# A change to a kernel

A Trainium2 kernel in raw Bass. Each change is traced through the code before it is run; then its result is given, and at the end why.

## The inputs

From the reference program:

~~~python
kernel_name = 'mk_gnn_resnorm_d4_gnn_r32_1283e8'
~~~

The reference program's inputs, by name, type and shape:

~~~text
x: float32 [50000, 128]
src: int32 [25000]
dst: int32 [25000]
edge_attr_16: float32 [25000, 16]
edge_type_8: int32 [25000]
edge_weight: float32 [25000]
edge_weight1: float32 [25000, 1]
L0_gnn_Wl0: float32 [128, 128]
L0_gnn_bl0: float32 [128]
L0_gnn_Wr0: float32 [128, 128]
L0_gnn_Wl1: float32 [128, 128]
L0_gnn_bl1: float32 [128]
L0_gnn_Wr1: float32 [128, 128]
L0_gnn_Wl2: float32 [128, 128]
L0_gnn_bl2: float32 [128]
L0_gnn_Wr2: float32 [128, 128]
L1_gnn_bond_W: float32 [16, 128]
L1_gnn_bond_b: float32 [128]
L1_gnn_eps: float32 [1]
L1_gnn_W1: float32 [128, 256]
L1_gnn_b1: float32 [256]
L1_gnn_W2: float32 [256, 128]
L1_gnn_b2: float32 [128]
L2_gnn_t: float32 [128]
L2_gnn_W1: float32 [128, 128]
L2_gnn_b1: float32 [128]
L2_gnn_g1: float32 [128]
L2_gnn_be1: float32 [128]
L2_gnn_W2: float32 [128, 128]
L2_gnn_b2: float32 [128]
L2_gnn_g2: float32 [128]
L2_gnn_be2: float32 [128]
L2_gnn_Wt: float32 [128, 128]
L2_gnn_bt: float32 [128]
L3_gnn_W1: float32 [8, 128, 128]
L3_gnn_loop_w1: float32 [128, 128]
L3_gnn_b1: float32 [128]
L3_gnn_W2: float32 [8, 128, 128]
L3_gnn_loop_w2: float32 [128, 128]
L3_gnn_b2: float32 [128]
~~~

## The kernel

This version passes the check below. Parts that the changes do not touch are left out, as marked.

~~~python
from contextlib import ExitStack
import concourse.bass as bass
from concourse import mybir
F32 = mybir.dt.float32
F16 = mybir.dt.float16
I32 = mybir.dt.int32
U16 = mybir.dt.uint16
ALU = mybir.AluOpType
ACT = mybir.ActivationFunctionType
AX = mybir.AxisListType
P = 128
N, E, D = 50000, 25000, 128
TILES = -(-E // P)
LAST = E - (TILES - 1) * P
BATCH = 7
BATCHES = TILES // BATCH
RING = 4
HALF = 512
PAIR = 2 * HALF
ROWS = HALF // P
LW = 3
NPAIR = -(-N // PAIR)
NHALF = 2 * NPAIR
BLOCKS = PAIR // P
TOP = N - PAIR
EVERY = 3
GROUP = 2
MORE = 2
REL = 8
DE = 16
HT = TILES // 2
GROUPS = -(-TILES // GROUP)
TURNS = BATCHES // RING
EPS = 1e-5
assert TILES % BATCH == 0 and BATCHES % RING == 0 and TILES % 2 == 0
SAGE, GIN, GCN, RGCN = "sage", "gin", "gcn", "rgcn"
class Round:
    def __init__(self, kind, layer, source, out, res=None, relu=False, norm=False):
        self.kind, self.layer, self.source, self.out = kind, layer, source, out
# ... lines 40 to 43 left out
class StepSemaphores:
    PAIRS = ("loaded", "put", "feature_stored", "residual", "scaled_stored", "dinv_loaded")
    NAMES = ("taken", "high", "low", "every", "out", "feature", "rows", "rows_copied", "turned", "turn_copied", "agg",
             "bn", "var", "std", "rstd", "moved", "normed", "copied", "turned_edges", "masked_done", "masked_used",
             "hidden_made", "hidden_done", "scaled", "emb_done", "emb_used", "gelu_done", "weighed_edges",
             "gain_step", "gained", "bn2", "var2", "std2", "rstd2", "moved2", "normed2", "sum_made")
    def __init__(self, shared, totals, part, rel):
# ... lines 51 to 57 left out
        self.loaded, self.stored = pair("loaded", 16 * NPAIR), pair("put", 16 * NPAIR)
        self.batch_in = one("taken", 0 if rel else BATCHES + gin)
        self.hi_done = one("high", (1 + rel) * BATCHES)
        self.lo_done = one("low", (1 + rel) * BATCHES)
        self.every_ready = one("every", NHALF)
        self.out_done = one("out", NHALF)
        self.feature_done = one("feature", NHALF)
        self.rows_done = one("rows", NHALF)
# ... lines 66 to 68 left out
        self.agg_done = one("agg", NHALF, rows and not rel)
        self.feature_stored = pair("feature_stored", 16 * NPAIR, not last)
        self.scaled_stored = pair("scaled_stored", 16 * NPAIR, gin)
        self.scaled = one("scaled", NPAIR, gin or part == 4)
        self.dinv_loaded = pair("dinv_loaded", 16 * NPAIR, gcn)
        self.gain_step, self.gained = one("gain_step", NPAIR, gcn), one("gained", NPAIR, gcn)
        self.bn2, self.var2, self.std2 = one("bn2", NPAIR, two), one("var2", NPAIR, two), one("std2", NPAIR, two)
        self.rstd2, self.moved2, self.normed2 = one("rstd2", NPAIR, two), one("moved2", NPAIR, two), one("normed2", NPAIR, two)
# ... lines 77 to 79 left out
        self.emb_done = one("emb_done", 2 * BATCHES + 2, gin)
        self.emb_used = one("emb_used", 2 * BATCHES + 4, gin)
        self.gelu_done = one("gelu_done", BATCHES + 1, gin)
        self.weighed = one("weighed_edges", BATCHES + 1, gin)
        self.res_loaded = pair("residual", 16 * NPAIR, last and part != 4)
        self.bn_done = one("bn", NHALF, last)
        self.var_done = one("var", NPAIR, last)
        self.std_done = one("std", NPAIR, last)
        self.rstd_done = one("rstd", NPAIR, last)
        self.moved = one("moved", NPAIR, last)
        self.normed = one("normed", NPAIR, last)
        self.copied = one("copied", BATCHES, rel)
        self.et_done = one("turned_edges", 2 * (BATCHES + 1), rel)
        self.masked_done = one("masked_done", 2 * REL * BATCHES, rel)
        self.masked_used = one("masked_used", REL * (2 * BATCHES + 1), rel)
class RoundSemaphores:
    def __init__(self, weights_in, weights_before, oh_ready, oh_used):
        self.weights_in, self.weights_before = weights_in, weights_before
        self.oh_ready, self.oh_used = oh_ready, oh_used
ROUNDS = [
    Round(SAGE, 0, "x", "s1", relu=True),
    Round(SAGE, 1, "s1", "s2", relu=True),
    Round(SAGE, 2, "s2", "x1", res="x", norm=True),
# ... lines 103 to 109 left out
def part_of(rd):
    return {(SAGE, 0): 0, (SAGE, 1): 1, (SAGE, 2): 2, (RGCN, 1): 0, (RGCN, 2): 2, (GIN, 0): 3, (GCN, 1): 4, (GCN, 2): 5}[rd.kind, rd.layer]
def build_gnn(nc, A, out_ap, rounds=ROUNDS):
    ctx = ExitStack()
    with ctx:
# ... lines 115 to 118 left out
        def sem(name):
            return ctx.enter_context(nc.semaphore(name))
        def flat(ap):
            return ap.rearrange("p a d -> p (a d)")
        dram = {"x": A["x"], "out": out_ap}
        feature = [nc.dram_tensor(f"feature{k}", (NHALF, P, HALF), F32, kind="Internal").ap() for k in range(2)]
        list2_dram = nc.dram_tensor("list2_scratch", (NHALF + 1, LW), U16, kind="Internal").ap()
        for name in ("s1", "s2", "x1", "x2", "x3"):
            dram[name] = nc.dram_tensor(f"node_{name}", (N, D), F32, kind="Internal").ap()
        type_dram = nc.dram_tensor("type_scratch", (BATCHES, BATCH * P), F16, kind="Internal").ap()
        dinv_dram = nc.dram_tensor("dinv_scratch", (NHALF, HALF), F32, kind="Internal").ap()
        raw = sb("raw", [P, RING * BATCH, D])
        msg = sb("msg", [P, TILES, 2 * D], F16)
        edge_v = sb("edge_v", [P, BATCH, D])
        attr_now = sb("attr_now", [P, P])
# ... lines 134 to 137 left out
        type_in = sb("type_in", [P, RING, BATCH * P], F16)
# ... lines 139 to 163 left out
        bond = sb("bond", [P, BATCH, D])
# ... lines 165 to 174 left out
        odd_i = agg_t[:, 1, 0:2 * NPAIR + 2].bitcast(I32)
# ... lines 176 to 189 left out
        before, diag = (edge_v[:, k, :] for k in range(2))
# ... lines 191 to 194 left out
        tile_no, odd_f = flat(v[:, 2:4, :])[:, 0:TILES], flat(v[:, 4:6, :])[:, 0:2 * NPAIR + 2]
# ... lines 196 to 221 left out
        QUARTERS = ((0, 4), (4, BATCH))
# ... lines 223 to 234 left out
        pads_set = sem("pads_set")
        edges_in = sem("edges_in")
        iotas = sem("iotas")
        dve_prep = sem("dve_prep")
        prep_to_pe = sem("prep_to_pe")
        pe_prep = sem("pe_prep")
        rows_ready = sem("rows_ready")
        rows_stored = sem("rows_stored")
        dinv_turned, dinv_copied, dinv_stored = sem("dinv_turned"), sem("dinv_copied"), sem("dinv_stored")
        lists_in = sem("lists_in")
        types_ready = sem("types_ready")
        types_stored = sem("types_stored")
        inv_ready = sem("inv_ready")
        passed = sem("passed")
        gathered = [sem(f"gathered{q}") for q in range(RING)]
        deg_ready, deg_root = sem("deg_ready"), sem("deg_root")
        const_pe, const_used, constants = sem("const_pe"), sem("const_used"), sem("constants")
        constants_of = {3: 1, 4: 2, 5: 3}
        per_batch = [BATCH + (rd.kind in (GIN, RGCN)) for rd in rounds]
        landed_before = [TURNS * sum(per_batch[:r]) for r in range(len(rounds))]
        def round_weights(rd):
            def rep(name):
                return A[name].partition_broadcast(P)
            if rd.kind == GIN:
                out = [(w[:, q, :], A["L1_gnn_W1"][:, q * D:(q + 1) * D]) for q in range(2)]
# ... lines 260 to 268 stand in the diff
                out = [(w[:, 0, :], A[f"L2_gnn_W{k}"]), (bias[:, :], rep(f"L2_gnn_b{k}")),
                       (gain[:, :], rep(f"L2_gnn_g{k}")), (shift[:, :], rep(f"L2_gnn_be{k}"))]
                if k == 1:
                    out += [(w[:, 1, :], A["L2_gnn_Wt"]), (t_col[:, :], A["L2_gnn_t"].rearrange("(p o) -> p o", o=1)),
                            (bt[:, :], rep("L2_gnn_bt"))]
                return out
            k = rd.layer
            return [(w[:, 0:REL, :], A[f"L3_gnn_W{k}"].rearrange("r i o -> i r o")),
                    (w[:, REL, :], A[f"L3_gnn_loop_w{k}"]), (bias[:, 0:1], A[f"L3_gnn_b{k}"].rearrange("(p o) -> p o", o=1))]
        sage_weights = [(w[:, j, :], A[f"L0_gnn_{name}"]) for j, name in enumerate(
# ... lines 279 to 284 stand in the diff
        S = [StepSemaphores(shared, totals, part_of(rd), rd.kind == RGCN) for rd in rounds]
        weights_in = sem("weights_in")
        weights_of = [16 * len(round_weights(rd)) if rd.kind != SAGE else 0 for rd in rounds]
        R = [RoundSemaphores(weights_in, sum(weights_of[:r]), sem(f"oh_ready{r}"), sem(f"oh_used{r}"))
# ... lines 289 to 294 stand in the diff
            return nc.values_load_multi_w_load_instructions(
                entries, engines=[kind], min_val=0, max_val=(1 << 16) - 1,
                skip_runtime_bounds_check_because="unsigned entries that the setup computes and clamps")[1]
        def batch_range(e0, e1):
            return e0.with_bounds(min_val=0, max_val=BATCHES), e1.with_bounds(min_val=0, max_val=BATCHES)
        def items_of(t0, i0, i1):
            return t0.with_bounds(min_val=0, max_val=TILES - EVERY), i0, i1
        def tile_of(t0, i0, i, j):
            return (t0 + (i - i0) * GROUP + (EVERY + j)).with_bounds(min_val=0, max_val=TILES - 1)
        def ring_place(i, j):
            return ((i % MORE) * GROUP + (2 * EVERY + j)).with_bounds(
                min_val=2 * EVERY, max_val=2 * EVERY + MORE * GROUP - 1)
        def each_batch(eng, e0, e1, body):
            with eng.If(e0 < e1):
                with eng.Fori(e0, e1) as e:
                    body(e.with_bounds(min_val=0, max_val=BATCHES - 1))
        def wait_apart(eng, semaphore, value):
            if isinstance(semaphore, Counted):
                semaphore, value = semaphore.semaphore, value + semaphore.base
            eng.wait_ge(semaphore, value)
            eng.sem_inc(passed, 1)
# ... lines 316 to 318 left out
        def half_of(it, a):
            return (0 if isinstance(it, int) and it == NPAIR - 1 else it * (-PAIR) + TOP) + a * HALF
# ... lines 321 to 330 left out
        def wait(eng, counted, value):
            if not isinstance(value, int) or value > 0:
                eng.wait_ge(counted.semaphore, value + counted.base)
        def run_steps(eng, step, end=NPAIR - 1, begin=2, extra=1):
            for it in range(begin):
                step(it)
            with eng.Fori(begin, end) as it:
                step(it)
            for it in range(end, NPAIR + extra):
                step(it)
        def all_stored(eng, r):
            for counted_ in S[r].stored + (S[r].scaled_stored if rounds[r].kind == GIN else []):
                wait(eng, counted_, 16 * NPAIR)
        def pair_list(eng, kind, row):
            i0, t0, e0, i1, t1, e1, i2 = unsigned(lists2[0:1, bass.ds(row * LW, 2 * LW + 1)], kind)
            return batch_range(e0, e1), (items_of(t0, i0, i1), items_of(t1, i1, i2))
        def single_list(eng, kind, row):
            i0, t0, e0, i1 = unsigned(lists2[0:1, bass.ds(row * LW, LW + 1)], kind)
            return items_of(t0, i0, i1)
        def wide_list(eng, kind, row):
            i0, t0, e0, i1, t1, same_e, i2, t2, e1 = unsigned(lists2[0:1, bass.ds(row * LW, 3 * LW)], kind)
            return batch_range(e0, e1), (items_of(t0, i0, i1), items_of(t1, i1, i2))
        def batch_list(eng, kind, it):
            e0, i0, t0, e1 = unsigned(lists2[0:1, bass.ds((it * 2 + 2) * LW + 2, LW + 1)], kind)
            return batch_range(e0, e1)
# ... lines 356 to 363 stand in the diff
        def _(sp):
            sp.wait_ge(pads_set, 1)
            for name, buf in edge_arrays:
                sp.dma_start(buf[:, :], A[name]).then_inc(edges_in, 16)
            flat_dst = A["dst_flat"]
            sp.dma_start(dst_rows[:, 0, :], flat_dst[0:HT * P].rearrange("(p e) -> p e", e=P)).then_inc(edges_in, 16)
# ... lines 370 to 380 left out
            def sage(r, rd, k):
                q = S[r]
                features = feature[0 if k != 2 or rd.kind == RGCN else 1]
                source_rows, res_rows = dram["x" if k in (1, 2) else rd.source], dram[rd.res or "x"]
                def load(it, a):
                    if not exists(it):
                        return
                    wait(sp, q.out_done if k else q.turned, it * 2 + (a - 1))
# ... lines 389 to 392 left out
                    if k >= 4:
                        wait(sp, q.feature_done, it * 2 + (a - 1))
                        sp.dma_start(dinv_row[:, a, :], dinv_dram[bass.ds(it * 2 + a, 1), :].partition_broadcast(P)
# ... lines 396 to 404 left out
                def store_scaled(it):
                    if not exists(it):
                        return
                    for a in range(2):
                        if isinstance(it, int) and it == NPAIR - 1:
                            wait(sp, q.scaled_stored[a], 16 * it)
                    wait(sp, q.scaled, it + 1)
                    for a in range(2):
                        sp.dma_start(half_rows(dram["s1"], it, a), half_buf(u, a)).then_inc(q.scaled_stored[a].semaphore, 16)
                def store_feature(it, a):
# ... lines 415 to 423 stand in the diff
                    wait(sp, q.rows_copied, it * 2 + (a + 1))
                    sp.dma_start(half_rows(dram[f"s{k + 1}"], it, a), half_buf(o, a)).then_inc(q.stored[a].semaphore, 16)
# ... lines 426 to 431 stand in the diff
                    wait(sp, q.scaled if k == 4 else q.normed2 if k == 5 else q.normed, it + 1)
                    for a in range(2):
                        sp.dma_start(half_rows(dram[rd.out], it, a), half_buf(o, a)).then_inc(q.stored[a].semaphore, 16)
                def step(it):
                    load(it + 1, 0)
                    if k == 3:
# ... lines 438 to 453 left out
                    elif k == 1:
# ... lines 455 to 460 left out
                    elif k == 1:
                        store_feature(it, 1)
                        store_table(it, 0)
                    else:
                        store_rows(it - 1)
                if k >= 4:
# ... lines 467 to 472 stand in the diff
                run_steps(sp, step, NPAIR - 2, begin=3 if k >= 4 else 2, extra=2 if k >= 4 else 1)
                if k == 3:
                    store_scaled(NPAIR - 1)
                if k < 2:
                    for a in range(2):
                        wait(sp, q.feature_stored[a], 16 * NPAIR)
            for dst_ap, src_ap in sage_weights:
                sp.dma_start(dst_ap, src_ap).then_inc(sage_weights_in, 16)
            for r, rd in enumerate(rounds):
                s = R[r]
                if r:
                    all_stored(sp, r - 1)
# ... lines 485 to 492 stand in the diff
        def _(pool):
            nc.gpsimd.iota(col_i[:, :], pattern=[[1, ROWS], [ROWS, P]], base=0, channel_multiplier=0).then_inc(iotas, 1)
            nc.gpsimd.iota(lane_i[:, :], pattern=[[1, 2 * P]], base=0, channel_multiplier=0).then_inc(iotas, 1)
            nc.gpsimd.iota(odd_i[:, :], pattern=[[2, NPAIR + 1], [0, 2]], base=-1, channel_multiplier=0).then_inc(iotas, 1)
            nc.gpsimd.iota(row_i[:, :], pattern=[[0, 1]], base=0, channel_multiplier=1).then_inc(iotas, 1)
            nc.gpsimd.iota(base_i[:, :], pattern=[[-PAIR, NPAIR], [HALF, 2]], base=TOP,
                           channel_multiplier=0).then_inc(iotas, 1)
            pool.wait_ge(edges_in, 16 * edge_loads)
            def gather_batch(r, src_d, e):
                for j in range(BATCH):
                    t = e * BATCH + j
                    nc.gpsimd.indirect_dma_start(
                        out=raw[:, (e % RING) * BATCH + j, :], out_offset=None, in_=src_d,
                        in_offset=bass.IndirectOffsetOnAxis(ap=src_i[:, t:t + 1], axis=0),
# ... lines 507 to 515 stand in the diff
                    if e >= RING:
                        wait(pool, q.emb_used, 2 * (e - RING + 1) + 2)
                    gather_batch(r, src_d, e)
                def hand_over(e):
                    if e < BATCHES:
                        pool.wait_ge(gathered[e % RING], 16 * (per_batch[r] * (e // RING + 1) + landed_before[r]))
                    pool.sem_inc(q.batch_in.semaphore, 1)
                def weigh(e):
                    wait(pool, q.gelu_done, e + 1)
                    at = min(e, BATCHES - 1) * BATCH
# ... lines 526 to 532 stand in the diff
                for e in range(BATCHES + 1):
                    weigh(e)
                    if e + 1 < BATCHES:
                        attributes(e + 1)
                    if e + 2 < BATCHES:
                        gather(e + 2)
                    if e < BATCHES:
                        hand_over(e + 1)
            def sage(r, src_d, rel, weight):
                q = S[r]
                if rel:
                    pool.wait_ge(types_stored, 16)
                def hand_over(e):
                    slot = e % RING
                    pool.wait_ge(gathered[slot], 16 * (per_batch[r] * (e // RING + 1) + landed_before[r]))
                    if rel:
                        wait(pool, q.et_done, 2 * e + 2)
                        nc.gpsimd.tensor_copy(edge_v[:, :, :], raw[:, slot * BATCH:(slot + 1) * BATCH, :]
                                              ).then_inc(q.copied.semaphore, 1)
                        return
                    if e == 0 and r == 0:
                        pool.wait_ge(inv_ready, 1)
                    mine = raw[:, slot * BATCH:(slot + 1) * BATCH, :]
                    share = weight[:, e * BATCH:(e + 1) * BATCH].unsqueeze(2).to_broadcast([P, BATCH, D])
                    nc.gpsimd.tensor_tensor(mine, mine, share, ALU.mult).then_inc(q.batch_in.semaphore, 1)
                for e in range(BATCHES):
                    if e >= RING:
                        wait(pool, q.copied if rel else q.lo_done, e - RING + 1)
                    gather_batch(r, src_d, e)
                    if rel:
                        if e >= RING:
# ... lines 564 to 582 stand in the diff
            PT = mybir.EngineType.Activation
            act.wait_ge(lists_in, 16)
            act.wait_ge(sage_weights_in, 16 * len(sage_weights))
            def sage(r, k, rel):
                q = S[r]
                def gelu(e):
                    wait_apart(act, q.emb_used, 2 * e + 4)
                    nc.scalar.activation(flat(edge_v[:, :, :]), flat(edge_v[:, :, :]), ACT.Gelu
                                         ).then_inc(q.gelu_done.semaphore, 1)
                def batch(e):
                    if k == 3:
                        wait_apart(act, q.weighed, e + 1)
                        nc.scalar.activation(msg[:, bass.ds(e * BATCH, BATCH), 0:D], edge_v[:, :, :], ACT.Copy
# ... lines 596 to 598 left out
                    if not rel:
                        wait_apart(act, q.batch_in, e + 1)
                    if rel:
                        for part, (j0, j1) in enumerate(QUARTERS):
                            wait_apart(act, q.masked_used, e * (2 * REL) + (REL * (part + 2)))
                            nc.scalar.activation(
                                msg[:, bass.ds(e * BATCH + j0, j1 - j0), 0:D],
# ... lines 606 to 608 left out
                    nc.scalar.activation(msg[:, bass.ds(e * BATCH, BATCH), 0:D],
                                         raw[:, bass.ds((e % RING) * BATCH, BATCH), :], ACT.Copy).then_inc(q.hi_done.semaphore, 1)
                def batches(it):
                    if exists(it + 1):
                        each_batch(act, *batch_list(act, PT, it), batch)
                def turn_copy(it, a):
# ... lines 615 to 617 left out
                    wait(act, q.out_done, it * 2 + (a - 1))
                    nc.scalar.activation(h_t[:, a, :], p_tr[:, :], ACT.Copy).then_inc(q.turn_copied.semaphore, 1)
                def sums_out(it, a):
                    if not exists(it):
                        return
                    wait(act, q.out_done, it * 2 + (a + 1))
                    wait(act, q.hidden_made, it * 4 + (2 * a - 2))
                    nc.scalar.activation(agg_t[:, a, :], p_agg[:, a, :], ACT.Copy).then_inc(q.feature_done.semaphore, 1)
                def hidden(it, a):
                    if not exists(it):
                        return
                    wait(act, q.rows_done, it * 2 + (a - 1))
# ... lines 630 to 633 left out
                def feature_out(it, a):
                    if not exists(it):
                        return
                    wait(act, q.out_done, it * 2 + (a + 1))
                    wait(act, q.rows_done, it * 2 + (a - 1))
                    if k < 2:
                        wait(act, q.feature_stored[a], it * 16)
                    nc.scalar.activation(half_buf(u, a), (p_agg if k or rel else p_dense)[:, a, :],
                                         ACT.Relu if k < 2 else ACT.Identity,
                                         bias=bias[:, 0:1] if rel else sage_bias[:, k:k + 1]
                                         ).then_inc(q.feature_done.semaphore, 1)
                def table_out(it, a):
                    if not exists(it):
                        return
                    wait(act, q.rows_done, it * 2 + (a + 1))
                    wait(act, q.stored[a], it * 16)
                    nc.scalar.activation(half_buf(o, a), (p_dense if rel else p_wide)[:, a, :], ACT.Copy).then_inc(q.rows_copied.semaphore, 1)
# ... lines 651 to 670 left out
                def relu_out(it, a):
                    if exists(it):
                        wait_apart(act, q.rows_done, it * 2 + (a + 1))
                        nc.scalar.activation(flat(v_ring[:, bass.ds((it % 2) * BLOCKS + 4 * a, 4), :]), p_dense[:, a, :], ACT.Relu
                                             ).then_inc(q.rows_copied.semaphore, 1)
                def normalise_rows(it):
# ... lines 677 to 679 left out
                    wait(act, q.scaled if k == 4 else q.gained, it)
# ... lines 681 to 685 left out
                def scale_rows(it):
                    if not exists(it):
                        return
                    wait(act, q.gained, it + 1)
# ... lines 690 to 705 left out
                    for a in range(2):
                        wait(act, q.stored[a], it * 16)
                    for b in range(BLOCKS):
                        last = nc.scalar.activation(o[:, b, :], total[:, b, :], ACT.Identity,
                                                    bias=nmr[1][:, b:b + 1], scale=rstd[1][:, b:b + 1])
                    last.then_inc(q.normed2.semaphore, 1)
# ... lines 712 to 724 stand in the diff
                        return
                    if k == 0:
                        turn_copy(it, 1)
                        feature_out(it, 0)
                        table_out(it - 1, 1)
                        turn_copy(it + 1, 0)
                        feature_out(it, 1)
                        table_out(it, 0)
                    elif k == 1:
# ... lines 734 to 737 left out
                    elif k == 3:
# ... lines 739 to 752 left out
                early_batches(act, PT, batch)
                if k == 0:
                    turn_copy(0, 0)
                elif k == 3:
                    sums_out(0, 0)
                elif k < 3:
                    feature_out(0, 0)
                run_steps(act, step, begin=3 if k >= 4 else 2, extra=2 if k >= 4 else 1)
            for r, rd in enumerate(rounds):
                s = R[r]
                if rd.kind == SAGE:
                    sage(r, rd.layer, False)
                    if rd.layer == 2:
# ... lines 766 to 768 left out
                act.wait_ge(s.weights_in, weights_of[r] + s.weights_before)
                sage(r, part_of(rd), rd.kind == RGCN)
        @block.tensor
        def _(pe):
            PT = mybir.EngineType.PE
# ... lines 774 to 808 left out
            def sage(r, k, rel):
                q, rounds_s = S[r], R[r]
# ... lines 811 to 820 left out
                if rel:
                    pe.sem_inc(q.et_done.semaphore, 2)
                    pe.sem_inc(q.masked_used.semaphore, REL)
                into = p_dense if rel else p_wide
                def embed(e):
                    wait_apart(pe, q.batch_in, e + 1)
                    for part, (j0, j1) in enumerate(QUARTERS):
                        wait_apart(pe, q.emb_used, 2 * e + (part + 1))
                        nc.tensor.matmul(embedded[part][:, 0:(j1 - j0) * D], attr_now[0:BATCH * DE + 1, :],
                                         flat(bond[0:BATCH * DE + 1, j0:j1, :]), start=True, stop=True
                                         ).then_inc(q.emb_done.semaphore, 1)
                def batch(e):
# ... lines 833 to 836 left out
                    if not is_zero(e):
                        wait_apart(pe, q.lo_done, e * 2)
# ... lines 839 to 851 left out
                def item(a, t, slot, first):
                    oh = tile_ap(onehot, slot)
                    if k == 2 and not rel:
# ... lines 855 to 862 left out
                def items(it, a, these):
                    t0, i0, i1 = these
                    wait(pe, q.feature_done if k or rel else q.agg_done, it * 2 + (a - 1))
                    wait_apart(pe, q.every_ready, it * 2 + (a + 1))
                    for j in range(EVERY):
                        item(a, (t0 + j).with_bounds(min_val=0, max_val=TILES - 1), EVERY * a + j, j == 0)
                    with pe.If(i0 < i1):
                        with pe.Fori(i0, i1) as i:
# ... lines 871 to 874 left out
                def first_half(it, a, these):
                    items(it, a, these)
                    if k >= 3:
# ... lines 878 to 882 left out
                        last.then_inc(q.out_done.semaphore, 1)
                        return
                    if k:
                        wait(pe, q.loaded[a], it * 16 + 16)
                        nc.tensor.matmul(p_agg[:, a, :], w[:, REL if rel else 3 if k == 1 else 5, :], half_buf(h_in, a), start=False,
                                         stop=True, skip_group_check=True).then_inc(q.out_done.semaphore, 1)
# ... lines 889 to 894 left out
                def second_half(it, a):
# ... lines 896 to 898 left out
                    if rel:
                        nc.tensor.matmul(p_agg[:, a, :], w[:, REL, :], h_t[:, a, :], start=False, stop=True,
                                         skip_group_check=True).then_inc(q.out_done.semaphore, 1)
# ... lines 902 to 905 left out
                    nc.tensor.matmul(p_dense[:, a, :], w[:, 0, :], agg_t[:, a, :], start=False, stop=True
                                     ).then_inc(q.out_done.semaphore, 1)
# ... lines 908 to 915 left out
                def biased_rows(it, a):
# ... lines 917 to 925 left out
                    last.then_inc(q.rows_done.semaphore, 1)
                def layer_rows(it, a):
# ... lines 928 to 935 left out
                    last.then_inc(q.rows_done.semaphore, 1)
                def residual_sum(it, a):
                    if not exists(it):
                        return
                    wait(pe, q.gained, it)
# ... lines 941 to 944 left out
                def rows(it, a):
# ... lines 946 to 949 left out
                    for b in range(4):
                        if k < 2 and not rel:
# ... lines 952 to 955 left out
                    last.then_inc(q.rows_done.semaphore, 1)
                def step(it):
                    if exists(it + 1):
                        these, (now, after) = (wide_list if rel or k == 3 else pair_list)(pe, PT, it * 2 + 1)
                    elif exists(it):
                        now = single_list(pe, PT, it * 2 + 1)
                    if k == 3:
                        if exists(it + 1):
                            each_batch(pe, *these, batch)
                        if exists(it):
                            first_half(it, 1, now)
                        hidden(it, 0)
                        biased_rows(it - 1, 1)
                        if exists(it + 1):
                            wait_apart(pe, q.lo_done, these[1])
                            first_half(it + 1, 0, after)
# ... lines 972 to 974 left out
                    if k >= 4:
                        if exists(it):
                            first_half(it, 1, now)
# ... lines 978 to 981 left out
                        if exists(it + 1):
                            first_half(it + 1, 0, after)
                        layer_rows(it, 1)
                        return
                    if rel and exists(it + 1):
                        each_batch(pe, *these, batch)
                    if exists(it):
                        first_half(it, 1, now)
# ... lines 990 to 994 left out
                    if exists(it + 1):
                        if rel:
                            wait_apart(pe, q.lo_done, these[1] * 2)
                        first_half(it + 1, 0, after)
                    if k == 0:
                        second_half(it, 1)
                        rows(it, 0)
# ... lines 1002 to 1011 stand in the diff
                s = R[r]
                if rd.kind == SAGE:
                    sage(r, rd.layer, False)
                    continue
                pe.wait_ge(s.weights_in, weights_of[r] + s.weights_before)
                if rd.kind == GCN and rd.layer == 1:
# ... lines 1018 to 1020 left out
                sage(r, part_of(rd), rd.kind == RGCN)
        @block.vector
        def _(dve):
            PT = mybir.EngineType.DVE
# ... lines 1025 to 1031 left out
            V.memset(bond[:, :, :], 0.0)
            V.memset(attr_now[:, :], 1.0).then_inc(pads_set, 1)
# ... lines 1034 to 1110 left out
            link(V.tensor_scalar(o[g, 1, 0:BATCHES], colf[g, 0:BATCHES], float(BATCH), needed, ALU.mult, ALU.is_lt))
            link(V.tensor_reduce(n_batches[g, :], o[g, 1, 0:BATCHES], AX.X, ALU.add))
            link(V.tensor_scalar(some, rowf[g, :], 1.0 / 3.0, 0.5, ALU.mult, ALU.add))
            link(V.tensor_scalar(some, some, float(BATCHES), None, ALU.min))
            link(V.tensor_tensor(n_batches[g, :], n_batches[g, :], some, ALU.max))
            link(V.tensor_scalar(far, rowf[g, :], float(NHALF - 1), float(BATCHES), ALU.is_equal, ALU.mult))
# ... lines 1117 to 1170 left out
            def sage_round(r, k, rel):
                q, rounds_s = S[r], R[r]
                def embedded_sum(e):
                    wait_apart(dve, q.batch_in, e + 1)
                    for part, (j0, j1) in enumerate(QUARTERS):
                        wait_apart(dve, q.emb_done, 2 * e + (part + 1))
                        V.tensor_tensor(
                            edge_v[:, j0:j1, :], raw[:, bass.ds((e % RING) * BATCH + j0, j1 - j0), :],
                            embedded[part][:, 0:(j1 - j0) * D].rearrange("p (j d) -> p j d", d=D), ALU.add
                            ).then_inc(q.emb_used.semaphore, 1)
                def batch(e):
                    if k == 3:
                        wait_apart(dve, q.hi_done, e + 1)
                        V.tensor_tensor(msg[:, bass.ds(e * BATCH, BATCH), D:2 * D], edge_v[:, :, :],
                                        msg[:, bass.ds(e * BATCH, BATCH), 0:D], ALU.subtract
                                        ).then_inc(q.lo_done.semaphore, 1)
                        wait_apart(dve, q.lo_done, e + 1)
                        embedded_sum(e + 1)
                        return
                    if rel:
# ... lines 1191 to 1200 left out
                        for part, (j0, j1) in enumerate(QUARTERS):
                            wait(dve, q.hi_done, e * 2 + (part + 1))
                            V.tensor_tensor(msg[:, bass.ds(e * BATCH + j0, j1 - j0), D:2 * D],
                                            related[part][:, 0:(j1 - j0) * D].rearrange("p (j d) -> p j d", d=D),
                                            msg[:, bass.ds(e * BATCH + j0, j1 - j0), 0:D], ALU.subtract
                                            ).then_inc(q.lo_done.semaphore, 1)
                        return
                    wait(dve, q.hi_done, e + 1)
                    V.tensor_tensor(msg[:, bass.ds(e * BATCH, BATCH), D:2 * D],
                                    raw[:, bass.ds((e % RING) * BATCH, BATCH), :],
                                    msg[:, bass.ds(e * BATCH, BATCH), 0:D], ALU.subtract).then_inc(q.lo_done.semaphore, 1)
                def onehots(it, a, these):
                    t0, i0, i1 = these
                    def compare(slot, t):
                        return V.tensor_scalar(tile_ap(onehot, slot), iota[:, :], dst_f[:, bass.ds(t, 1)],
                                               negbase[:, bass.ds(it * 2 + a, 1)], ALU.subtract, ALU.is_equal)
                    if k:
                        wait(dve, q.out_done, it * 2 + (a - 1))
                    elif rel:
                        wait(dve, q.turned, it * 2 + (a - 1))
                    for j in range(EVERY):
                        last = compare(EVERY * a + j, (t0 + j).with_bounds(min_val=0, max_val=TILES - 1))
                    last.then_inc(q.every_ready.semaphore, 1)
                    with dve.If(i0 < i1):
                        with dve.Fori(i0, i1) as i:
                            dve.wait_ge(rounds_s.oh_used, i + 1)
                            for j in range(GROUP):
                                last = compare(ring_place(i, j), tile_of(t0, i0, i, j))
                            last.then_inc(rounds_s.oh_ready, 1)
                def sums(it, a):
                    if k or rel or not exists(it):
                        return
                    wait(dve, q.turned, it * 2 + (a + 1))
                    wait(dve, q.out_done, it * 2 + (a - 1))
                    V.tensor_copy(agg_t[:, a, :], p_agg[:, a, :]).then_inc(q.agg_done.semaphore, 1)
                def degrees(it, a):
                    if k != 2 or rel or not exists(it):
                        return
                    wait_apart(dve, q.out_done, it * 2 + (a + 1))
                    V.tensor_reduce(deg[:, bass.ds(it * BLOCKS + 4 * a, 4)],
                                    p_dense[:, a, 0:16].rearrange("p (b c) -> p b c", c=4)[:, :, 0:3], AX.X, ALU.add)
                def add(it, a):
                    if k < 2 or not exists(it):
                        return
                    wait(dve, q.rows_done, it * 2 + (a + 1))
# ... lines 1246 to 1248 left out
                    V.tensor_tensor(v_ring[:, bass.ds((it % 2) * BLOCKS + 4 * a, 4), :],
                                    (p_dense if rel or k == 3 else p_wide)[:, a, :].rearrange("p (b d) -> p b d", d=D),
# ... lines 1251 to 1273 left out
                def scaled_sums(it, a):
                    if not exists(it):
                        return
                    wait(dve, q.out_done, it * 2 + (a + 1))
                    wait(dve, q.dinv_loaded[a], it * 16 + 16)
                    wait(dve, q.rows_done, it * 2 + (a - 1))
# ... lines 1280 to 1283 left out
                def gain_and_shift(it):
# ... lines 1285 to 1289 left out
                    if k == 4:
                        V.tensor_tensor(u[:, :, :], u[:, :, :], wide(bt), ALU.add).then_inc(q.gained.semaphore, 1)
# ... lines 1292 to 1294 left out
                    V.tensor_tensor(total[:, :, :], u[:, :, :], p_wide[:, :, :].rearrange("p a (b d) -> p (a b) d", d=D),
                                    ALU.add).then_inc(q.gained.semaphore, 1)
                    wait_apart(dve, q.gained, it + 1)
# ... lines 1298 to 1314 left out
                def gcn_step(it):
                    if exists(it + 1):
                        these, (now, after) = pair_list(dve, PT, it * 2 + 2)
                        each_batch(dve, *these, batch)
                        onehots(it + 1, 0, now)
# ... lines 1320 to 1322 left out
                    if exists(it + 1):
                        onehots(it + 1, 1, after)
# ... lines 1325 to 1338 left out
                def gin_step(it):
                    if exists(it + 1):
                        these, (now, after) = pair_list(dve, PT, it * 2 + 2)
                        each_batch(dve, *these, batch)
                        onehots(it + 1, 0, now)
# ... lines 1344 to 1346 left out
                    if exists(it + 1):
                        onehots(it + 1, 1, after)
# ... lines 1349 to 1351 left out
                def step(it):
# ... lines 1353 to 1359 left out
                    if exists(it + 1):
                        these, (now, after) = pair_list(dve, PT, it * 2 + 2)
                        each_batch(dve, *these, batch)
                    degrees(it, 0)
                    if exists(it + 1):
                        onehots(it + 1, 0, now)
                    scale_and_move(it - 1)
                    add(it, 0)
                    statistics(it, 0)
                    sums(it, 1)
                    degrees(it, 1)
                    if exists(it + 1):
# ... lines 1372 to 1383 stand in the diff
                if k == 3:
                    scale_rows(NPAIR - 1)
            def exact_parts(row, parts):
                link(V.tensor_copy(part_half[0], row[0:3, :]))
                link(V.tensor_tensor(part_rest, row[0:3, :], part_half[0], ALU.subtract))
                link(V.tensor_copy(part_half[1], part_rest))
# ... lines 1390 to 1417 left out
            for r, rd in enumerate(rounds):
                s = R[r]
                if rd.kind == SAGE:
                    sage_round(r, rd.layer, False)
                    if rd.layer < 2:
# ... lines 1423 to 1432 left out
                dve.wait_ge(s.weights_in, weights_of[r] + s.weights_before)
                if rd.kind != RGCN:
                    round_constants(part_of(rd))
                sage_round(r, part_of(rd), rd.kind == RGCN)
def kernel(**inputs):
# ... lines 1438 to 1446 left out
    def by_batch(a):
        full = _np.zeros((TILES * P, DE), a.dtype)
        full[:E] = a[::-1]
        return _np.ascontiguousarray(full.reshape(BATCHES, BATCH, P, DE).transpose(0, 1, 3, 2)).reshape(
            BATCHES, BATCH * DE, P)
    nc = _bacc.Bacc("TRN2", target_bir_lowering=False, num_devices=1)
    laid = {"dst_flat": _np.ascontiguousarray(_np.asarray(inputs["dst"])[::-1])}
    for name, a in inputs.items():
# ... lines 1455 to 1457 left out
        elif name == "edge_attr_16":
            a = by_batch(a)
        elif name == "L1_gnn_b1":
# ... lines 1461 to 1463 left out
    for name, a in laid.items():
        arrays[f"in_{name}"] = a
        aps[name] = nc.dram_tensor(f"in_{name}", a.shape, _mybir.dt.from_np(a.dtype), kind="ExternalInput").ap()
    out = nc.dram_tensor("out", (N, D), F32, kind="ExternalOutput").ap()
    build_gnn(nc, aps, out)
    return _run(nc, [arrays], core_ids=[0]).results[0]["out"]
~~~

## The check

Each version is built for the chip and then run in the instruction-level simulator with its race detector on. The run must end, and the outputs must be finite and agree with the reference within bounds. A version can fail by a data race, a semaphore race, a deadlock, NaN or inf, wrong values, a read of memory that it has not written, or a refusal by the build. The simulator fills memory that was never written with NaN and refuses most reads of bytes that still belong to an earlier tile. The race detector takes semaphore waits and drains, with what follows from them, as order. Queue order serves between TensorE's matmuls and transposes, except in the row-tile case below; on another engine it does not order a compute instruction's write after an earlier compute instruction's read, whatever the distance. It also counts as data races, when nothing orders them, two engines on one PSUM bank and 32-partition quadrant, reads included; two matmuls from different row tiles of one tiling mode into one bank and quadrant; and two Pool instructions in which different Q7 cores both read or both write the same 16 partitions, the cores being counted from each operand's start partition. A wait on an engine's compute instruction covers its earlier compute instructions. Most reads of SBUF or PSUM bytes last written under another tensor's name are refused, padding included.

## Change 1, to the kernel above

~~~diff
--- before.py
+++ after.py
@@ -260,9 +260,6 @@
                 out += [(w[:, 2 + q, :], A["L1_gnn_W2"][q * P:(q + 1) * P, :]) for q in range(2)]
                 out += [(bias[:, :], rep("L1_gnn_b2")), (b1_col[:, :], A["L1_gnn_b1"]),
                         (one_eps[:, :], rep("L1_gnn_eps"))]
-                for j in range(BATCH):
-                    out.append((bond[j * DE:(j + 1) * DE, j, :], A["L1_gnn_bond_W"]))
-                    out.append((bond[BATCH * DE:BATCH * DE + 1, j, :], A["L1_gnn_bond_b"].partition_broadcast(1)))
                 return out
             if rd.kind == GCN:
                 k = rd.layer
@@ -279,6 +276,10 @@
             ("Wl0", "Wr0", "Wl1", "Wr1", "Wl2", "Wr2"))]
         sage_weights += [(sage_bias[:, k:k + 1], A[f"L0_gnn_bl{k}"].rearrange("(p o) -> p o", o=1)) for k in range(3)]
         sage_weights_in = sem("sage_weights_in")
+        bond_weights = [(bond[j * DE:(j + 1) * DE, j, :], A["L1_gnn_bond_W"]) for j in range(BATCH)]
+        bond_weights += [(bond[BATCH * DE:BATCH * DE + 1, j, :], A["L1_gnn_bond_b"].partition_broadcast(1))
+                         for j in range(BATCH)]
+        bond_in = sem("bond_in")
         shared = {name: sem(name) for name in StepSemaphores.NAMES}
         shared.update({f"{name}{a}": sem(f"{name}{a}") for name in StepSemaphores.PAIRS for a in range(2)})
         totals = dict.fromkeys(shared, 0)
@@ -289,6 +290,8 @@
              for r in range(len(rounds))]
         def is_zero(it):
             return isinstance(it, int) and it == 0
+        def is_last(it):
+            return isinstance(it, int) and it == NPAIR - 1
         def exists(it):
             return not isinstance(it, int) or 0 <= it < NPAIR
         def unsigned(entries, kind):
@@ -356,8 +359,9 @@
         def early_batches(eng, kind, body):
             (end,) = unsigned(lists2[0:1, LW + 2:LW + 3], kind)
             end = end.with_bounds(min_val=1, max_val=BATCHES)
-            with eng.Fori(0, end) as e:
-                body(e.with_bounds(min_val=0, max_val=BATCHES - 1))
+            if body:
+                with eng.Fori(0, end) as e:
+                    body(e.with_bounds(min_val=0, max_val=BATCHES - 1))
             return end
         block = ctx.enter_context(nc.Block())
         @block.sync
@@ -415,9 +419,19 @@
                     if exists(it):
                         wait(sp, q.feature_done, it * 2 + (a + 1))
                         sp.dma_start(half_block(feature[k], it, a), half_buf(u, a)).then_inc(q.feature_stored[a].semaphore, 16)
+                def next_weights():
+                    if r + 1 == len(rounds) or rounds[r + 1].kind == SAGE:
+                        return
+                    wait(sp, q.rows_done, NHALF)
+                    if k == 4:
+                        wait(sp, q.gained, NPAIR)
+                    for dst_ap, src_ap in round_weights(rounds[r + 1]):
+                        sp.dma_start(dst_ap, src_ap).then_inc(R[r + 1].weights_in, 16)
                 def store_table(it, a):
                     if not exists(it):
                         return
+                    if isinstance(it, int) and it == NPAIR - 1 and a == 0:
+                        next_weights()
                     if isinstance(it, int) and it == NPAIR - 1:
                         for a_ in range(2):
                             wait(sp, q.stored[a_], 16 * it)
@@ -426,6 +440,8 @@
                 def store_rows(it):
                     if not exists(it):
                         return
+                    if isinstance(it, int) and it == NPAIR - 1:
+                        next_weights()
                     for a in range(2):
                         if isinstance(it, int) and it == NPAIR - 1:
                             wait(sp, q.stored[a], 16 * it)
@@ -467,6 +483,9 @@
                     sp.wait_ge(dinv_stored, 16)
                 load(0, 0)
                 load(0, 1)
+                if r == 1:
+                    for dst_ap, src_ap in bond_weights:
+                        sp.dma_start(dst_ap, src_ap).then_inc(bond_in, 16)
                 if k == 3:
                     sp.wait_ge(dinv_copied, 1)
                     sp.dma_start(dinv_dram, h_t[0:NHALF, 0, :]).then_inc(dinv_stored, 16)
@@ -485,8 +504,6 @@
                 if rd.kind == SAGE:
                     sage(r, rd, rd.layer)
                     continue
-                for dst_ap, src_ap in round_weights(rd):
-                    sp.dma_start(dst_ap, src_ap).then_inc(s.weights_in, 16)
                 sage(r, rd, part_of(rd))
             all_stored(sp, len(rounds) - 1)
         @block.gpsimd
@@ -507,9 +524,11 @@
                     ).then_inc(gathered[e % RING], 16)
             def gin_edges(r, src_d):
                 q = S[r]
+                pool.dma_start(attr_now[0:BATCH * DE, :], A["edge_attr_16"][0:1, :, :].rearrange("o f e -> f (o e)")
+                               ).then_inc(gathered[0], 16)
+                all_stored(pool, r - 1)
                 def attributes(e):
-                    if e:
-                        wait(pool, q.emb_done, 2 * e)
+                    wait(pool, q.emb_done, 2 * e)
                     pool.dma_start(attr_now[0:BATCH * DE, :], A["edge_attr_16"][e:e + 1, :, :].rearrange("o f e -> f (o e)")
                                    ).then_inc(gathered[e % RING], 16)
                 def gather(e):
@@ -526,7 +545,6 @@
                     share = ew1[:, at:at + BATCH].unsqueeze(2).to_broadcast([P, BATCH, D])
                     nc.gpsimd.tensor_tensor(edge_v[:, :, :], edge_v[:, :, :], share, ALU.mult
                                             ).then_inc(q.weighed.semaphore, 1)
-                attributes(0)
                 gather(0)
                 hand_over(0)
                 gather(1)
@@ -564,19 +582,19 @@
                             wait(pool, q.lo_done, 2 * (e - RING + 1))
                         pool.dma_start(type_in[:, e % RING, :], type_dram[e:e + 1, :].partition_broadcast(P)
                                        ).then_inc(gathered[e % RING], 16)
-                    if e > 1:
+                    if e > 2:
                         hand_over(e - 1)
-                    elif e == 0:
-                        hand_over(0)
+                    elif e < 2:
+                        hand_over(e)
                 hand_over(BATCHES - 1)
             for r, rd in enumerate(rounds):
                 s = R[r]
-                if r:
-                    all_stored(pool, r - 1)
                 src_d = dram[rd.source]
                 if rd.kind == GIN:
                     gin_edges(r, src_d)
                     continue
+                if r:
+                    all_stored(pool, r - 1)
                 sage(r, src_d, int(rd.kind == RGCN), ew if rd.kind == GCN else inv_e)
         @block.scalar
         def _(act):
@@ -712,13 +730,18 @@
                 def step(it):
                     batches(it)
                     if k >= 4:
-                        relu_out(it - 1, 1)
+                        if not is_last(it - 1):
+                            relu_out(it - 1, 1)
                         deviation(it - 1)
+                        if is_last(it):
+                            relu_out(it, 0)
+                            relu_out(it, 1)
                         if k == 4:
                             scale_rows(it - 2)
                         else:
                             second_deviation(it - 2)
-                        relu_out(it, 0)
+                        if not is_last(it):
+                            relu_out(it, 0)
                         normalise_rows(it - 1)
                         if k == 5:
                             second_normalise(it - 2)
@@ -1002,10 +1025,10 @@
                     else:
                         rows(it, 1)
                 if k == 3:
+                    pe.wait_ge(bond_in, 16 * len(bond_weights))
                     embed(0)
-                if rel or k == 3:
-                    end = early_batches(pe, PT, batch)
-                    wait_apart(pe, q.lo_done, end * (1 + rel))
+                end = early_batches(pe, PT, batch if rel or k == 3 else None)
+                wait_apart(pe, q.lo_done, end * (1 + rel))
                 first_half(0, 0, single_list(pe, PT, 0))
                 run_steps(pe, step, begin=3 if k >= 4 else 2, extra=2 if k >= 4 else 1)
             for r, rd in enumerate(rounds):
@@ -1372,12 +1395,14 @@
                         onehots(it + 1, 1, after)
                     add(it, 1)
                     statistics(it, 1)
+                if r:
+                    wait(dve, S[r - 1].out_done, NHALF)
+                now, after = pair_list(dve, PT, 0)[1]
+                onehots(0, 0, now)
+                onehots(0, 1, after)
                 if k == 3:
                     embedded_sum(0)
                 early_batches(dve, PT, batch)
-                now, after = pair_list(dve, PT, 0)[1]
-                onehots(0, 0, now)
-                onehots(0, 1, after)
                 if k >= 4:
                     scaled_sums(0, 0)
                 run_steps(dve, step, begin=3 if k >= 3 else 2, extra=2 if k >= 4 else 1)
~~~

### Trace

1. Hunks in order.
 - `round_weights` (GIN): the 14 `bond` loads leave it, so `weights_of` and `weights_before` shrink.
 - New `bond_weights` (14 DMAs) and semaphore `bond_in`.
 - New `is_last`.
 - `early_batches`: `body` may be None; it still returns `end`.
 - SP `next_weights`, called in `store_table(NPAIR-1, 0)` and `store_rows(NPAIR-1)`: the next round's `w`, `bias`, `gain`, `shift` and so on. The load after `all_stored` is removed.
 - SP, `r == 1`: the `bond` DMAs.
 - Pool GIN: first `attr_now` DMA placed before `all_stored`; `attributes(0)` removed.
 - Pool `sage`: `hand_over` order; `all_stored` placed after the GIN branch.
 - ACT, k >= 4: both `relu_out` halves of the last pair move forward.
 - PE: a `bond_in` wait; a `lo_done` wait in every round.
 - DVE: `onehots(0, *)` before `early_batches`, with a wait on the previous `out_done`.

2. `bond`. Does the DMA overwrite the zero memset unordered? DVE issues `V.memset(bond...)`, then `V.memset(attr_now...).then_inc(pads_set, 1)`, and SP starts with `sp.wait_ge(pads_set, 1)`; that wait covers the earlier memset. The reader is `embed`, and PE waits `16 * len(bond_weights)` = 224 before `embed(0)`. The 14 destinations are disjoint: partitions 16j..16j+15 of column block j, and row 112 of each block. Both users take their counts from list lengths. Closed.

3. `weights_in`. Could increments for round r+1 satisfy a wait of round r? `next_weights` in round r runs only after `wait(sp, q.rows_done, NHALF)`. PE, ACT and DVE all passed their round-r wait before contributing to those rows. The cumulative base stays right because each list is issued once: SAGE successors return early, and the other kinds reach `store_rows` or, for RGCN layer 1, `store_table(NPAIR-1, 0)`.

4. Do loads into `w` overtake readers? `rows_done` at NHALF is a PE completion, and earlier PE reads of `w` are covered. The RGCN `bias[:, 0:1]` is read in ACT `feature_out`, which precedes the rows that use its output. `b1_col` belongs to the hidden stage, before the rows. In GCN layer 1, DVE reads `gain` and `bt` in `gain_and_shift`, whose final instruction increments `gained`; hence `if k == 4: wait(sp, q.gained, NPAIR)`. After GCN layer 2 the RGCN list writes `w` and `bias` only, so `gain` and `shift` are untouched. Closed for the printed readers.

5. Can SP stall on itself in `store_table(NPAIR-1, 0)`, now waiting for both halves' rows? The last ACT `table_out(NPAIR-1, 1)` waits `stored[1] >= 16*(NPAIR-1)`, satisfied by the store of pair NPAIR-2. `feature_out` waits only for feature stores of pair NPAIR-2. Neither needs the store of half 0 of the last pair. No cycle from the printed lines.

6. Earlier weights let ACT, PE and DVE enter the next round before `all_stored`. What was guarded by it? Ordinary aggregation remains behind gathers: Pool still executes `all_stored(pool, r - 1)` before them, and `batch_in` and `lo_done` follow. The exception is constants. DVE runs `round_constants` directly after the weights wait, and PE has a GCN branch there. Their scratch and PSUM targets are in omitted lines. `rows_done` alone does not prove that DVE `add` has read the last PSUM rows or that the stores have read `u` and `o`, so overlap there would race. No printed line shows such an overlap; this risk stays open.

7. Pool GIN. `attr_now` rows 0..111 are first DMA-written before `all_stored`; they are read only by `embed`. The increment goes to `gathered[0]`, and batch 0 still totals 7 gathers plus 1 attribute load, 128, matching `per_batch` 8. Later calls are `attributes(e + 1)`, so `wait(pool, q.emb_done, 2 * e)` has e >= 1: at e = 1 it waits for both matmuls of batch 0. The row of ones at partition 112 is untouched. Closed.

8. Pool `sage`. Trips: e=0 hands 0; e=1 hands 1; e=2 none; e=3 hands 2; e=4 waits for batch 0, gathers 4, hands 3; e=27 hands 26; afterwards 27. With TILES = 196 and BATCHES = 28 each occurs once. For RGCN, `hand_over(1)` waits `et_done` >= 4, which needs PE's work on batch 0, whose gather and type load are already issued. No cycle.

9. DVE and PE start. Formerly DVE's `every_ready` followed `early_batches` and so implied the split messages. Now it comes first. Does PE read `msg` too soon? PE obtains `end` from the same list entry and waits `lo_done` at `end * (1 + rel)`; `end` covers both halves of pair 0. Later pairs keep `each_batch` before `onehots(it + 1, ...)`.

10. Are old one-hots overwritten? The first `out_done` waits have values -1 and 0 and are skipped, but `wait(dve, S[r - 1].out_done, NHALF)` covers all PE reads of the previous round.

11. Could the new order block the one-hot ring? DVE waits `oh_used` at i+1 while PE waits `lo_done`, which DVE makes later. A block needs more groups in pair 0 than the initial credit. The ring has MORE = 2 groups of 2 beyond three fixed tiles per half. With 25000 edges over 50000 nodes a half averages 256 edges; if pair 0 is at that average, each of its halves has two tiles or three with a straddle, so about zero groups. The credit line is omitted, but it had to exist for the first group. A `dst` that gives pair 0 more than two groups would deadlock.

12. ACT tail, L = NPAIR-1. Step L now has `relu_out(L-1,1)`, `deviation(L-1)`, `relu_out(L,0)`, `relu_out(L,1)`, then `scale_rows(L-2)` or `second_deviation(L-2)`, then `normalise_rows(L-1)`. Step NPAIR skips `relu_out(L,1)`, so each half is still made once, before `deviation(L)`.

13. Two suspicions there. First, `v_ring` place L % 2 was pair L-2's. The old order put `scale_rows(L-2)`, with its wait `gained >= L-1`, before the overwrite. The new order relies on what `deviation(L-1)` waits for. If DVE finishes `gain_and_shift(L-2)` before pair L-1's variance, the earlier normalisation is covered; DVE's order lines are omitted. Second, `relu_out(L,1)` needs `layer_rows(L,1)`. If PE first performed `residual_sum(L, *)`, it would need `gained >= L`, hence `normalise_rows(L-1)`, which now comes later: a cycle. With `residual_sum(L-1, *)` there it needs only pair L-2, already normalised in step L-1. The choice is omitted, so neither suspicion becomes a fault.

14. Weighing. The printed edits carry matching waits: `bond_in`, the explicit `lo_done`, the previous `out_done`, and `gained` for GCN weights. The riskiest new access is the last pair's `relu_out` into `v_ring`, with the constants' scratch next; the printed line nearest to closing the first is `deviation(it - 1)` kept before it. No certain failure is established. The forecast is a pass with substantial doubt; a data race would be the likeliest failure.

Verdict before the run: it passes the check (chance of passing: 60 in 100).

### Result

The version passed the check. It also gave the right result on a Trainium2 chip.

## Why change 1 passed

A near version read memory that it had not written, or went out of bounds:

~~~text
RuntimeError: Attempt to read data for sbuf tensor msg (id: 7) accessed memory that's partially uninitialized
~~~

From that version to this one:

~~~diff
--- before.py
+++ after.py
@@ -360,6 +360,7 @@
             (end,) = unsigned(lists2[0:1, LW + 2:LW + 3], kind)
             end = end.with_bounds(min_val=1, max_val=BATCHES)
-            with eng.Fori(0, end) as e:
-                body(e.with_bounds(min_val=0, max_val=BATCHES - 1))
+            if body:
+                with eng.Fori(0, end) as e:
+                    body(e.with_bounds(min_val=0, max_val=BATCHES - 1))
             return end
         block = ctx.enter_context(nc.Block())
@@ -1027,7 +1028,6 @@
                     pe.wait_ge(bond_in, 16 * len(bond_weights))
                     embed(0)
-                if rel or k == 3:
-                    end = early_batches(pe, PT, batch)
-                    wait_apart(pe, q.lo_done, end * (1 + rel))
+                end = early_batches(pe, PT, batch if rel or k == 3 else None)
+                wait_apart(pe, q.lo_done, end * (1 + rel))
                 first_half(0, 0, single_list(pe, PT, 0))
                 run_steps(pe, step, begin=3 if k >= 4 else 2, extra=2 if k >= 4 else 1)
~~~

The place most easily broken is PE's start in each round. `onehots(0, 0, now)` and `onehots(0, 1, after)` now precede `early_batches(dve, PT, batch)` on DVE. Before the change, `every_ready` was incremented only after DVE had written the early low halves of `msg`, each after `hi_done`. PE's wait on `every_ready` therefore implied complete messages. After the change it implies only one-hots.

What keeps this right is `wait_apart(pe, q.lo_done, end * (1 + rel))`, now run in every round. `end` is the batch count that DVE's own early loop uses. For rounds where PE makes no batches, `early_batches` gets `None` and only returns `end`, which is what `if body:` is for.

The near version kept that wait under `if rel or k == 3`. In the first round (`k == 0`, not `rel`), PE could pass `every_ready` and multiply by `msg` before ACT and DVE had filled it. The message names `msg` as partially uninitialized. The reader is likely the first PE matmul of `first_half(0, 0, ...)`; the message does not name the instruction. The rule comes from the check's text and the message: most reads of never-written memory are refused, this one of `msg` among them. In later SAGE and GCN rounds, which also lacked the wait, the same gap would expose the previous round's `msg` bytes; not run.

The trace in hindsight. Step 9 decided it: it saw that `every_ready` lost its meaning and that `lo_done` replaces it. Recounted: 14 × 16 = 224; 8 × 16 = 128 for GIN batch 0; 196 tiles and 28 batches; 25000 / 98 is about 255 edges a half.

Step 14 ranked `relu_out` above this wait as the riskiest access, although the near version failed at the wait. Steps 6 and 13 rested on left-out lines: the scratch of `round_constants`, the waits in `deviation`, and which pair `residual_sum` takes. The pass settles these for the checked run.

Step 11's credit line is also left out; the run shows no ring deadlock for this input.

To carry over. When a producer's signal is moved ahead of other work on its engine, list every consumer that relied on that signal to cover the work, and check that each gets its own wait in every round kind, not only in those that already had one.
